# A change to a kernel

A Trainium2 kernel in raw Bass. Each change is traced through the code before it is run; then its result is given, and at the end why.

## The reference

~~~python
import numpy as np
import jax
import jax.numpy as jnp
def _softmax(x, axis=-1):
    return jax.nn.softmax(x, axis=axis)
def _gelu(x):
    return jax.nn.gelu(x, approximate=True)
def _silu(x):
    return jax.nn.silu(x)
def _sigmoid(x):
    return jax.nn.sigmoid(x)
def _layernorm(x, axis=-1, eps=1e-05):
    m = jnp.mean(x, axis=axis, keepdims=True)
    v = jnp.var(x, axis=axis, keepdims=True)
    return (x - m) / jnp.sqrt(v + eps)
def _scatter_add(tgt, idx, src, axis=0):
    return tgt.at[idx].add(src)
def _segment_sum(src, seg, n):
    return jax.ops.segment_sum(src, seg, n)
kernel_name = 'mk_macaron_d1_jaxref_r4_4f53df'
def setup_inputs(seed: int=0):
    np.random.seed(seed)
    _w = jnp.asarray
    def _L0_attn_setup():
        import jax, jax.numpy as jnp
        import numpy as np
        B, S, D, H, R = (8, 256, 256, 8, 32)
        DH = D // H
        def _lowrank(xh, U, V, b):
            t = jnp.einsum('bshd,hrd->bshr', xh, V)
            return jnp.einsum('bshr,hdr->bshd', t, U) + b
        key = jax.random.key(seed)
        ks = jax.random.split(key, 10)
        p = lambda k, shape: jax.random.normal(k, shape, dtype=jnp.float32) * 0.02
        return {'x': jax.random.normal(ks[0], (B, S, D), dtype=jnp.float32), 'Uq': p(ks[1], (H, DH, R)), 'Vq': p(ks[2], (H, R, DH)), 'bq': p(ks[3], (H, DH)), 'Uk': p(ks[4], (H, DH, R)), 'Vk': p(ks[5], (H, R, DH)), 'bk': p(ks[6], (H, DH)), 'Uv': p(ks[7], (H, DH, R)), 'Vv': p(ks[8], (H, R, DH)), 'bv': p(ks[9], (H, DH))}
    _L0_attn_in = _L0_attn_setup()
    def _L0_ffn_setup():
        import math
        import jax, jax.numpy as jnp
        import numpy as np
        B, T, D = (4, 1024, 256)
        H = 16
        HD = D // H
        CAP = int(1024 * 0.125)
        DFF = int(D * 4 * 2 / 3)
        EPS = 1e-06
        def rmsnorm(x, g):
            return x * jax.lax.rsqrt(jnp.mean(x * x, axis=-1, keepdims=True) + EPS) * g
        key = jax.random.key(seed)
        ks = jax.random.split(key, 9)
        s = lambda k, shape: jax.random.normal(k, shape, jnp.float32) * 0.02
        return {'x': jax.random.normal(ks[0], (B, T, D), jnp.float32), 'w_router': s(ks[1], (D,)), 'W_qkv': s(ks[2], (3 * D, D)), 'W_out': s(ks[3], (D, D)), 'g1': jnp.ones((D,), jnp.float32), 'g2': jnp.ones((D,), jnp.float32), 'W1': s(ks[4], (DFF, D)), 'W2': s(ks[5], (DFF, D)), 'W3': s(ks[6], (D, DFF))}
    _L0_ffn_in = _L0_ffn_setup()
    _d = {'L0_attn_x': _L0_attn_in['x'], 'L0_attn_Uq': _L0_attn_in['Uq'], 'L0_attn_Vq': _L0_attn_in['Vq'], 'L0_attn_bq': _L0_attn_in['bq'], 'L0_attn_Uk': _L0_attn_in['Uk'], 'L0_attn_Vk': _L0_attn_in['Vk'], 'L0_attn_bk': _L0_attn_in['bk'], 'L0_attn_Uv': _L0_attn_in['Uv'], 'L0_attn_Vv': _L0_attn_in['Vv'], 'L0_attn_bv': _L0_attn_in['bv'], 'L0_ffn_w_router': _L0_ffn_in['w_router'], 'L0_ffn_W_qkv': _L0_ffn_in['W_qkv'], 'L0_ffn_W_out': _L0_ffn_in['W_out'], 'L0_ffn_g1': _L0_ffn_in['g1'], 'L0_ffn_g2': _L0_ffn_in['g2'], 'L0_ffn_W1': _L0_ffn_in['W1'], 'L0_ffn_W2': _L0_ffn_in['W2'], 'L0_ffn_W3': _L0_ffn_in['W3']}
    _x0 = _d['L0_attn_x']
    _d['L0_attn_x'] = jax.random.normal(jax.random.fold_in(jax.random.key(seed), 1), (8, 2048, 256), dtype=_x0.dtype)
    del _x0
    return _d
def reference(L0_attn_x, L0_attn_Uq, L0_attn_Vq, L0_attn_bq, L0_attn_Uk, L0_attn_Vk, L0_attn_bk, L0_attn_Uv, L0_attn_Vv, L0_attn_bv, L0_ffn_w_router, L0_ffn_W_qkv, L0_ffn_W_out, L0_ffn_g1, L0_ffn_g2, L0_ffn_W1, L0_ffn_W2, L0_ffn_W3):
    def _L0_attn_ref(x, Uq, Vq, bq, Uk, Vk, bk, Uv, Vv, bv):
        import jax, jax.numpy as jnp
        import numpy as np
        B, S, D, H, R = (8, 256, 256, 8, 32)
        DH = D // H
        def _lowrank(xh, U, V, b):
            t = jnp.einsum('bshd,hrd->bshr', xh, V)
            return jnp.einsum('bshr,hdr->bshd', t, U) + b
        b_, s_, _ = x.shape
        xh = x.reshape(b_, s_, H, DH)
        q = _lowrank(xh, Uq, Vq, bq)
        k = _lowrank(xh, Uk, Vk, bk)
        v = _lowrank(xh, Uv, Vv, bv)
        scores = jnp.einsum('bqhd,bkhd->bhqk', q, k) / DH ** 0.5
        attn = jax.nn.softmax(scores, axis=-1)
        out = jnp.einsum('bhqk,bkhd->bqhd', attn, v)
        return out.reshape(b_, s_, D)
    def _L0_ffn_ref(x, w_router, W_qkv, W_out, g1, g2, W1, W2, W3):
        import math
        import jax, jax.numpy as jnp
        import numpy as np
        B, T, D = (4, 1024, 256)
        H = 16
        HD = D // H
        CAP = int(1024 * 0.125)
        DFF = int(D * 4 * 2 / 3)
        EPS = 1e-06
        def rmsnorm(x, g):
            return x * jax.lax.rsqrt(jnp.mean(x * x, axis=-1, keepdims=True) + EPS) * g
        Bq, Tq, Dq = x.shape
        scores = x @ w_router
        _, idx = jax.lax.top_k(scores, CAP)
        x_sel = jnp.take_along_axis(x, idx[:, :, None], axis=1)
        h = rmsnorm(x_sel, g1)
        qkv = (h @ W_qkv.T).reshape(Bq, CAP, 3, H, HD)
        q, k, v = jnp.moveaxis(qkv, 2, 0)
        att = jnp.einsum('bqhd,bkhd->bhqk', q, k) / math.sqrt(HD)
        mask = jnp.triu(jnp.ones((CAP, CAP), bool), 1)
        att = jnp.where(mask, -jnp.inf, att)
        att = jax.nn.softmax(att, axis=-1)
        o = jnp.einsum('bhqk,bkhd->bqhd', att, v).reshape(Bq, CAP, Dq)
        x_attn = o @ W_out.T
        h2 = rmsnorm(x_sel + x_attn, g2)
        x_ff = jax.nn.silu(h2 @ W1.T) * (h2 @ W2.T) @ W3.T
        x_proc = x_sel + x_attn + x_ff
        out = x.at[jnp.arange(Bq)[:, None], idx].set(x_proc)
        return out
    x = L0_attn_x
    x = x + 0.5 * _L0_ffn_ref(_layernorm(x, axis=-1), L0_ffn_w_router, L0_ffn_W_qkv, L0_ffn_W_out, L0_ffn_g1, L0_ffn_g2, L0_ffn_W1, L0_ffn_W2, L0_ffn_W3)
    x = x + _L0_attn_ref(_layernorm(x, axis=-1), L0_attn_Uq, L0_attn_Vq, L0_attn_bq, L0_attn_Uk, L0_attn_Vk, L0_attn_bk, L0_attn_Uv, L0_attn_Vv, L0_attn_bv)
    x = x + 0.5 * _L0_ffn_ref(_layernorm(x, axis=-1), L0_ffn_w_router, L0_ffn_W_qkv, L0_ffn_W_out, L0_ffn_g1, L0_ffn_g2, L0_ffn_W1, L0_ffn_W2, L0_ffn_W3)
    return x
_drawn_inputs = setup_inputs
def setup_inputs(seed=0):
    import zlib
    import numpy as np
    out = dict(_drawn_inputs(seed))
    spreads = {'L0_ffn_g1': (1.0, 0.6), 'L0_ffn_g2': (1.0, 0.6)}
    factors = {'L0_attn_Uq': 8.0,
     'L0_attn_Vq': 8.0,
     'L0_attn_bq': 8.0,
     'L0_attn_Uk': 8.0,
     'L0_attn_Vk': 8.0,
     'L0_attn_Uv': 8.0,
     'L0_attn_Vv': 8.0,
     'L0_attn_bv': 4.111,
     'L0_ffn_w_router': 8.0,
     'L0_ffn_W_qkv': 8.0,
     'L0_ffn_W_out': 8.0,
     'L0_ffn_W1': 8.0,
     'L0_ffn_W2': 8.0,
     'L0_ffn_W3': 8.0}
    for name, (base, spread) in spreads.items():
        noise = np.random.default_rng([zlib.crc32(name.encode()), seed]).standard_normal(out[name].shape)
        drawn = base * np.exp(spread * noise) if base else spread * noise
        out[name] = jnp.asarray(drawn.astype(out[name].dtype))
    for name, factor in factors.items():
        out[name] = (out[name] * factor).astype(out[name].dtype)
    return out
~~~

## The kernel

This version passes the check below. Parts that the changes do not touch are left out, as marked.

~~~python
from contextlib import ExitStack, contextmanager
import concourse.bass as bass
from concourse import mybir
P = 128
F32 = mybir.dt.float32
F32R = mybir.dt.float32r
U32 = mybir.dt.uint32
I32 = mybir.dt.int32
ALU = mybir.AluOpType
ACT = mybir.ActivationFunctionType
AX = mybir.AxisListType
B, S, D = 8, 2048, 256
T = S // P
H, DH = 8, 32
HG = P // DH
NG = H // HG
CAP = 128
FH, FD = 16, 16
DFF = 682
DFF_HALF = DFF // 2
DFF_TILES = (DFF + P - 1) // P
LN_EPS = 1e-5
RMS_EPS = 1e-6
LOWEST = -3.0e38
class Chain:
    def __init__(self, engine, semaphore, base=0):
        self.engine, self.semaphore, self.base, self.n = engine, semaphore, base, 0
    def step(self, instruction):
        self.n += 1
        instruction.then_inc(self.semaphore, 1)
        self.engine.wait_ge(self.semaphore, self.base + self.n)
        return instruction
@contextmanager
def cleared_semaphores(nc):
    used = []
    yield used
    nc.clear_and_free_semaphores(used)
    nc.all_engine_barrier()
def score_pass(nc, tag, x, add, w_router, y, scores):
    adding = add is not None
    with ExitStack() as ctx:
        used = ctx.enter_context(cleared_semaphores(nc))
        def sb(name, shape, dt=F32):
            return ctx.enter_context(nc.sbuf_tensor(f"{tag}_{name}", shape, dt))
        def sem(name):
            handle = nc.alloc_semaphore(f"{tag}_{name}")
            used.append(handle)
            return handle
        xb = sb("x", [P, 2, T, D])
        ab = sb("add", [P, 2, T, D]) if adding else None
        yb = sb("y", [P, 2, T, D])
        w = sb("w", [P, D])
# ... lines 53 to 60 left out
        pt = ctx.enter_context(nc.psum_tensor(f"{tag}_pt", [P, P], F32))
# ... lines 62 to 82 left out
            def load(i, k):
                b = 2 * i + k
                src = x[bass.ds(b * S, S), :].rearrange("(t p) d -> p t d", p=P)
                sp.dma_start(xb[:, k], src).then_inc(x_in[k], 16)
                if adding:
                    src = add[bass.ds(b * S, S), :].rearrange("(t p) d -> p t d", p=P)
                    sp.dma_start(ab[:, k], src).then_inc(a_in[k], 16)
# ... lines 90 to 96 left out
        @block.gpsimd
        def _(pool):
            nc.gpsimd.memset(ones[:], 1.0).then_inc(id_ready, 1)
            pool.wait_ge(id_ready, 1)
            nc.gpsimd.affine_select(out=ident[:], in_=ones[:], compare_op=ALU.is_equal, fill=0.0, base=0,
                                    pattern=[[-1, P]], channel_multiplier=1).then_inc(id_ready, 1)
            if adding:
                with pool.Fori(0, B // 2) as i:
                    for k in range(2):
                        pool.wait_ge(x_in[k], i * 16 + 16)
                        pool.wait_ge(a_in[k], i * 16 + 16)
                        for q in range(4):
                            t4 = slice(4 * q, 4 * q + 4)
# ... lines 110 to 176 left out
        def _(pe):
            pe.wait_ge(id_ready, 2)
            pe.wait_ge(scores_done, B)
            nc.tensor.transpose(pt[:], sall[:].rearrange("p b t -> p (b t)"), ident[:]).then_inc(transposed, 1)
def pick_tokens(nc, tag, scores, picked):
    with ExitStack() as ctx:
        used = ctx.enter_context(cleared_semaphores(nc))
        def sb(name, shape, dt=F32):
            return ctx.enter_context(nc.sbuf_tensor(f"{tag}_{name}", shape, dt))
        def sem(name):
            handle = nc.alloc_semaphore(f"{tag}_{name}")
            used.append(handle)
            return handle
# ... lines 190 to 197 left out
        pt = ctx.enter_context(nc.psum_tensor(f"{tag}_pt", [P, B], F32))
# ... lines 199 to 206 left out
        def _(sp):
            sp.dma_start(sc[:], scores.rearrange("(b t) p -> b (t p)", b=B)).then_inc(loaded, 16)
        @block.gpsimd
        def _(pool):
            nc.gpsimd.memset(ones[:], 1.0).then_inc(consts, 1)
            nc.gpsimd.iota(first_row_i[:], pattern=[[S, B]], base=0, channel_multiplier=0).then_inc(consts, 1)
            pool.wait_ge(consts, 2)
            nc.gpsimd.affine_select(out=ident[:], in_=ones[:], compare_op=ALU.is_equal, fill=0.0, base=0,
                                    pattern=[[-1, B]], channel_multiplier=1).then_inc(consts, 1)
            nc.gpsimd.tensor_copy(first_row[:], first_row_i[:]).then_inc(consts, 1)
# ... lines 217 to 232 left out
        def _(pe):
            pe.wait_ge(consts, 4)
            pe.wait_ge(indices_done, 1)
            nc.tensor.transpose(pt[:], indexf[:], ident[:]).then_inc(transposed, 1)
def routed_ffn(nc, tag, x, add, picked, w_qkvT, w_outT, g1, g2, w1T, w2T, w3T, y):
    adding = add is not None
    NB = 4
    ROUNDS = B // NB
    NC = D // P
    PAIRS = P // (2 * FD)
    GH = P // FD
    with ExitStack() as ctx:
        used = ctx.enter_context(cleared_semaphores(nc))
        def sb(name, shape, dt=F32):
            return ctx.enter_context(nc.sbuf_tensor(f"{tag}_{name}", shape, dt))
        def sem(name):
            handle = nc.alloc_semaphore(f"{tag}_{name}")
            used.append(handle)
            return handle
# ... lines 252 to 264 left out
        xs = sb("xs", [P, NB, D])
        ads = sb("ads", [P, NB, D]) if adding else None
        chosen = sb("chosen", [P, NB], U32)
        stats = sb("stats", [P, NB, 6])
# ... lines 269 to 289 left out
        ps = ctx.enter_context(nc.psum_tensor(f"{tag}_ps", [P, 8, 512], F32))
# ... lines 291 to 340 left out
        BANK_H = 4
        BANK_K, BANK_Q = 4, 6
        BANK_V = 0
        BANK_S = 0
        BANK_PT = 4
        BANK_O = 6
        BANK_W = 0
        BANK_H2 = 2
        def bank_up(s):
            return 4 * ((s + 1) % 2)
        block = ctx.enter_context(nc.Block())
        @block.sync
        def _(sp):
            sp.dma_start(wqkv[:], w_qkvT.rearrange("(c p) n -> p c n", p=P)).then_inc(weights_in, 16)
            sp.dma_start(wout[:], w_outT.rearrange("(c p) n -> p c n", p=P)).then_inc(weights_in, 16)
            sp.dma_start(w1[:], w1T.rearrange("(c p) n -> p c n", p=P)).then_inc(weights_in, 16)
            sp.dma_start(w2[:], w2T.rearrange("(c p) n -> p c n", p=P)).then_inc(weights_in, 16)
            full = DFF // P
            sp.dma_start(w3[:, 0:full, :], w3T[0:full * P, :].rearrange("(c p) n -> p c n", p=P)
                         ).then_inc(weights_in, 16)
            sp.dma_start(w3[0:DFF - full * P, full, :], w3T[full * P:DFF, :]).then_inc(weights_in, 16)
            sp.dma_start(gain[:, 0, :], g1).then_inc(weights_in, 16)
            sp.dma_start(gain[:, 1, :], g2).then_inc(weights_in, 16)
        WEIGHTS = 8 * 16
        @block.gpsimd
        def _(pool):
            own = Chain(pool, consts)
            own.step(nc.gpsimd.memset(ones[:], 1.0))
            own.step(nc.gpsimd.memset(zeros[:], 0.0))
# ... lines 370 to 373 left out
            nc.gpsimd.affine_select(out=head_half[:], in_=ones[:, 0:GH], compare_op=ALU.is_ge, fill=0.0, base=0,
                                    pattern=[[-FD, GH]], channel_multiplier=1).then_inc(consts, 1)
            pool.wait_ge(consts, 5)
            nc.gpsimd.affine_select(out=head_of[:], in_=head_half[:], compare_op=ALU.is_ge, fill=0.0, base=FD - 1,
                                    pattern=[[FD, GH]], channel_multiplier=-1).then_inc(consts, 1)
            with pool.Fori(0, ROUNDS) as i:
                def at(s):
                    return i * NB + s + 1
                pool.wait_ge(row_done, i * NB)
                nc.gpsimd.tensor_copy(chosen[:], picked[:, bass.ds(i * NB, NB)]).then_inc(chosen_done, 1)
                pool.wait_ge(chosen_done, i + 1)
                pool.sem_inc(gather_turn, 1)
                for s in range(NB):
                    index = chosen[:, s:s + 1]
# ... lines 388 to 394 left out
                if adding:
                    for s in range(NB):
                        pool.wait_ge(x_in[s], i * 32 + 32)
                        nc.gpsimd.tensor_tensor(xs[:, s, :], xs[:, s, :], ads[:, s, :],
                                                ALU.add).then_inc(rows_ready, 1)
                def shift(s):
                    pool.wait_ge(max_done, at(s))
                    nc.gpsimd.tensor_tensor(att[:, s], att[:, s], rowmax[:, s].unsqueeze(2).to_broadcast([P, FH, P]),
                                            ALU.subtract).then_inc(shifted_done, 1)
                def normalize(s):
                    pool.wait_ge(recip_done, at(s))
                    nc.gpsimd.tensor_tensor(att[:, s], att[:, s], rowsum[:, s].unsqueeze(2).to_broadcast([P, FH, P]),
                                            ALU.mult).then_inc(probs_done, 1)
# ... lines 408 to 412 left out
                for s in range(NB):
                    pool.wait_ge(row_done, at(s))
                    pool.sem_inc(scatter_turn, 1)
                    index = chosen[:, s:s + 1]
                    nc.gpsimd.indirect_dma_start(
                        out=y, out_offset=bass.IndirectOffsetOnAxis(ap=index, axis=0), in_=row[:, s, :],
                        in_offset=None).then_inc(row_out, 16)
                    pool.wait_ge(row_out, at(s) * 16)
        @block.vector
        def _(dve):
# ... lines 423 to 427 left out
            with dve.Fori(0, ROUNDS) as i:
                own = Chain(dve, dve_own, i * ROUND_STEPS + 1)
                def at(s):
                    return i * NB + s + 1
                def c(n):
                    return sm[:, n, :]
                def newton(r, var, scratch, out, done):
                    own.step(nc.vector.tensor_tensor(c(scratch), c(r), c(r), ALU.mult))
                    own.step(nc.vector.tensor_tensor(c(scratch), c(scratch), c(var), ALU.mult))
                    own.step(nc.vector.tensor_scalar(c(scratch), c(scratch), -0.5, 1.5, ALU.mult, ALU.add))
                    nc.vector.tensor_tensor(c(out), c(r), c(scratch), ALU.mult).then_inc(done, 1)
                    dve.wait_ge(done, i + 1)
                for s in range(NB):
                    if adding:
                        dve.wait_ge(rows_ready, at(s))
                    else:
                        dve.wait_ge(x_in[s], i * 16 + 16)
                    last = nc.vector.bn_stats(stats[:, s, :], xs[:, s, :])
# ... lines 446 to 500 left out
                def gate(s):
                    u = bank_up(s)
                    dve.wait_ge(tanh_done, at(s))
                    own.step(nc.vector.scalar_tensor_tensor(
                        act1[:, s % 2].rearrange("p (n f) -> p n f", n=2), sig[:, s % 2].rearrange("p (n f) -> p n f", n=2),
                        1.0, ps[:, u:u + 2, 0:DFF_HALF], ALU.add, ALU.mult))
                    if s >= 2:
                        dve.wait_ge(gated_turned, at(s - 2))
                    nc.vector.scalar_tensor_tensor(
                        gated[:, s % 2].rearrange("p (n f) -> p n f", n=2), act1[:, s % 2].rearrange("p (n f) -> p n f", n=2),
                        0.5, ps[:, u + 2:u + 4, 0:DFF_HALF], ALU.mult, ALU.mult).then_inc(gated_done, 1)
                def final_row(s):
                    u = bank_up(s)
                    dve.wait_ge(down_done, at(s))
                    own.step(nc.vector.tensor_tensor(proc[:, s, :], ps[:, u + 2, 0:D], xr[:, s, :], ALU.add))
                    nc.vector.scalar_tensor_tensor(row[:, s, :], proc[:, s, :], 0.5, xs[:, s, :],
                                                   ALU.mult, ALU.add).then_inc(row_done, 1)
# ... lines 518 to 528 left out
                def at(s):
                    return i * NB + s + 1
# ... lines 531 to 572 left out
                def tanh(s):
                    act.wait_ge(up_done, at(s))
                    u = bank_up(s)
                    if s >= 2:
                        act.wait_ge(gated_done, at(s - 2))
                    nc.scalar.activation(sig[:, s % 2].rearrange("p (n f) -> p n f", n=2), ps[:, u:u + 2, 0:DFF_HALF],
                                         ACT.Tanh, scale=0.5).then_inc(tanh_done, 1)
                def copy_gatedT(s):
                    u = bank_up(s)
                    act.wait_ge(gated_turned, at(s))
                    if s >= 2:
                        act.wait_ge(down_done, at(s - 2))
                    nc.scalar.copy(gatedT[:, s % 2, 0:4, :].rearrange("p a t -> p (a t)"), ps[:, u, :])
                    nc.scalar.copy(gatedT[:, s % 2, 4, :], ps[:, u + 1, 0:P])
                    nc.scalar.copy(gatedT[0:DFF - 5 * P, s % 2, 5, :], ps[0:DFF - 5 * P, u + 1, P:2 * P]
                                   ).then_inc(gatedT_done, 1)
# ... lines 589 to 599 left out
                def at(s):
                    return i * NB + s + 1
# ... lines 602 to 668 left out
                def up(s):
                    u = bank_up(s)
                    if s >= 2:
                        pe.wait_ge(row_done, at(s - 2))
                    for w, bank in ((w1, u), (w2, u + 2)):
                        for n in range(2):
                            for c in range(NC):
                                last = nc.tensor.matmul(ps[:, bank + n, 0:DFF_HALF], hT[:, c, s, :],
                                                        w[:, c, n * DFF_HALF:(n + 1) * DFF_HALF], start=(c == 0),
                                                        stop=(c == NC - 1))
                    last.then_inc(up_done, 1)
# ... lines 680 to 699 left out
ROUND_STEPS = 48
def project(nc, tag, x, lowrank, biases, v_bias, qk, v_dram):
    with ExitStack() as ctx:
        used = ctx.enter_context(cleared_semaphores(nc))
        def sb(name, shape, dt=F32):
            return ctx.enter_context(nc.sbuf_tensor(f"{tag}_{name}", shape, dt))
        def sem(name):
            handle = nc.alloc_semaphore(f"{tag}_{name}")
            used.append(handle)
            return handle
        NQ = 4
        TQ = T // NQ
# ... lines 712 to 725 left out
        pT = ctx.enter_context(nc.psum_tensor(f"{tag}_pT", [P, NG, 512], F32))
        pqk = ctx.enter_context(nc.psum_tensor(f"{tag}_pqk", [P, 2 * NG, 512], F32))
        pv = ctx.enter_context(nc.psum_tensor(f"{tag}_pv", [P, 2, 512], F32))
# ... lines 729 to 750 left out
        FACTORS = 2 * 3 * H * 16 + 3 * 16
        OWN = 10
        block = ctx.enter_context(nc.Block())
        @block.gpsimd
        def _(pool):
            nc.gpsimd.memset(ones[:], 1.0).then_inc(consts, 1)
            pool.wait_ge(consts, 1)
            nc.gpsimd.affine_select(out=ident[:], in_=ones[:], compare_op=ALU.is_equal, fill=0.0, base=0,
                                    pattern=[[-1, P]], channel_multiplier=1).then_inc(consts, 1)
# ... lines 760 to 770 left out
            def load(i, k):
                src = x[bass.ds((i * 2 + k) * S, S), :].rearrange("(t p) d -> p t d", p=P)
                sp.dma_start(xb[:, k], src).then_inc(x_in[k], 16)
            def store(i, k, n):
                at = (i * 2 + k) * NQ + n + 1
                tok = slice(n * TQ * P, (n + 1) * TQ * P)
                dst = qk[bass.ds(i * 2 + k, 1)].rearrange("a part g c s -> part c (a g) s")
                sp.wait_ge(hi_done, at * 4)
                sp.dma_start(dst[0, :, :, tok], hi[:, n % 2].bitcast(F32)).then_inc(hi_out[n % 2], 16)
                sp.wait_ge(lo_done, at * 4)
                sp.dma_start(dst[1, :, :, tok], lo[:, n % 2].bitcast(F32)).then_inc(lo_out[n % 2], 16)
                sp.wait_ge(v_copied, at * 2)
                sp.dma_start(v_dram[bass.ds((i * 2 + k) * S + n * TQ * P, TQ * P), :]
                             .rearrange("(t p) d -> p t d", p=P), v[:, n % 2]).then_inc(v_out[n % 2], 16)
# ... lines 785 to 797 left out
        def _(dve):
# ... lines 799 to 803 left out
            with dve.Fori(0, B // 2) as i:
                for k in range(2):
# ... lines 806 to 828 left out
                    for n in range(NQ):
                        at = b * NQ + n
                        dve.wait_ge(hi_done, at * 4)
                        if n >= 2:
                            dve.wait_ge(lo_out[n % 2], (i * 2 + k) * 32 + (n // 2) * 16)
                            dve.wait_ge(v_out[n % 2], (i * 2 + k) * 32 + (n // 2) * 16)
                        else:
                            dve.wait_ge(lo_out[n % 2], (i * 2 + k) * 32)
                            dve.wait_ge(v_out[n % 2], (i * 2 + k) * 32)
# ... lines 838 to 857 left out
                    def normal(n):
                        for t in range(n * TQ, (n + 1) * TQ):
                            nc.scalar.activation(xb[:, k, t, :], xb[:, k, t, :], ACT.Identity,
                                                 scale=sm[:, 6, t:t + 1], bias=sm[:, 7, t:t + 1]).then_inc(xh_done, 1)
# ... lines 862 to 875 left out
        def _(pe):
# ... lines 877 to 885 left out
            with pe.Fori(0, B // 2) as i:
                for k in range(2):
                    b = i * 2 + k
                    def turn(n):
                        for t in range(TQ):
                            if t == 0 or n == 0:
                                pe.wait_ge(xh_done, b * T + n * TQ + TQ)
                            for g in range(NG):
                                last = nc.tensor.transpose(pT[:, g, t * P:(t + 1) * P],
                                                           xb[:, k, n * TQ + t, g * P:(g + 1) * P], ident[:])
                        last.then_inc(turned, 1)
                    turn(0)
                    for n in range(NQ):
                        at = b * NQ + n
                        pe.wait_ge(xT_copied, at * NG + NG)
                        if n + 1 < NQ:
                            turn(n + 1)
                        for m in range(2 * NG):
                            pe.wait_ge(lo_done, (at - 1) * 4 + m + 1) if n > 0 else pe.wait_ge(lo_done, at * 4)
                            nc.tensor.matmul(pqk[:, m, :], w[:, m // NG, m % NG, :], xT[:, n % 2, m % NG, :],
                                             start=True, stop=True).then_inc(qk_done, 1)
                        pe.wait_ge(v_copied, at * 2)
                        for t in range(TQ):
                            for g in range(NG):
                                last = nc.tensor.matmul(pv[:, t // 2, (t % 2) * D + g * P:(t % 2) * D + (g + 1) * P],
                                                        xT[:, n % 2, g, t * P:(t + 1) * P], w[:, 2, g, :],
                                                        start=True, stop=True)
                        last.then_inc(v_done, 1)
def attend(nc, tag, qk, v_dram, out):
    UQ = 512
    NU = S // UQ
    NC = S // P
    QT = UQ // P
    TILES = NC * HG
    BU = NG * NU
    STACK = 3 * DH
    RING = 4 * HG
    PV_LAG = 6
    LEAD = 4 * NC // HG
    NQB = 4
    pool_chunks = [c for c in range(NC) if SUMMED_BY[c] == "P"]
    dve_chunks = [c for c in range(NC) if SUMMED_BY[c] == "D"]
    raw_chunks = [c for c in range(NC) if SUMMED_BY[c] == "R"]
    SCALE = float(DH) ** -0.5
    with ExitStack() as ctx:
        used = ctx.enter_context(cleared_semaphores(nc))
        def sb(name, shape, dt=F32):
            return ctx.enter_context(nc.sbuf_tensor(f"{tag}_{name}", shape, dt))
        def psum(name, shape):
            return ctx.enter_context(nc.psum_tensor(f"{tag}_{name}", shape, F32))
        def sem(name):
            handle = nc.alloc_semaphore(f"{tag}_{name}")
            used.append(handle)
            return handle
        qs = sb("qs", [STACK + 1, NQB, HG, UQ], F32R)
        ks = sb("ks", [STACK + 1, NG, HG, S], F32R)
        v = sb("v", [P, NG, NC, P])
        probs = sb("probs", [P, RING, UQ])
        pool_sum = sb("pool_sum", [P, 2, HG, UQ])
        dve_sum = sb("dve_sum", [P, 2, HG, UQ])
        part_max = sb("part_max", [P, HG, QT, 2])
        neg_max = sb("neg_max", [P, HG, QT])
        max_row = sb("max_row", [QT, HG, P], F32R)
        ones = sb("ones", [P, P])
        ident = sb("ident", [P, P])
        oT = sb("oT", [P, UQ])
        zT = sb("zT", [P, UQ])
        rz = sb("rz", [P, QT, HG])
        o = sb("o", [P, 2, QT, HG, DH])
        ps_max = psum("ps_max", [P, 2, 2, 512])
        ps_s = psum("ps_s", [P, 2, UQ])
        ps_acc = psum("ps_acc", [P, UQ])
        ps_misc = psum("ps_misc", [P, 512])
        load_turn = sem("load_turn")
        consts = sem("consts")
        ones_row = sem("ones_row")
        q_in = [sem(f"q_in{n}") for n in range(NQB)]
        k_in = [sem(f"k_in{n}") for n in range(NG)]
        v_in = [sem(f"v_in{n}") for n in range(NG)]
        max_scores = sem("max_scores")
        part_max_done = sem("part_max_done")
        neg_max_done = sem("neg_max_done")
        max_turned = sem("max_turned")
        max_row_done = sem("max_row_done")
        max_in = [sem(f"max_in{h}") for h in range(HG)]
        scores = sem("scores")
        exp_done = sem("exp_done")
        pv_done = sem("pv_done")
        pool_added = sem("pool_added")
        dve_added = sem("dve_added")
        z_done = sem("z_done")
        oT_done = sem("oT_done")
        zT_done = sem("zT_done")
# ... lines 979 to 987 left out
        def _(sp):
            def load_q(b, un):
                g, u, k = un // NU, un % NU, un % NQB
                src = qk[bass.ds(b, 1)].rearrange("a part g (h d) s -> part g d (a h) s", h=HG)
                cols = slice(u * UQ, (u + 1) * UQ)
                for r, part in enumerate((0, 1, 0)):
                    sp.dma_start(qs[r * DH:(r + 1) * DH, k].bitcast(F32), src[part, g, :, :, cols]
                                 ).then_inc(q_in[k], 16)
            def load_kv(b, g):
                src = qk[bass.ds(b, 1)].rearrange("a part g (h d) s -> part g d (a h) s", h=HG)
                for r, part in enumerate((0, 0, 1)):
                    sp.dma_start(ks[r * DH:(r + 1) * DH, g].bitcast(F32), src[part, NG + g]).then_inc(k_in[g], 16)
                sp.dma_start(v[:, g], v_dram[bass.ds(b * S, S), g * P:(g + 1) * P]
                             .rearrange("(c p) d -> p c d", p=P)).then_inc(v_in[g], 16)
            def max_rows(b, un):
                n = b * BU + un + 1
                for h in range(HG):
                    sp.wait_ge(max_row_done, n * HG + h + 1)
                    sp.dma_start(qs[STACK:STACK + 1, (un + 1) % NQB, h, :].bitcast(F32)
                                 .rearrange("a (t q) -> a t q", t=QT),
                                 max_row[:, h, :].bitcast(F32)).then_inc(max_in[h], 16)
# ... lines 1009 to 1014 left out
            def batch(b, after):
                for un in range(BU):
                    sp.wait_ge(scores, (b * BU + un) * TILES)
                    sp.sem_inc(load_turn, 1)
                    ahead = un + 3
                    load_q(b if ahead < BU else after, ahead % BU)
                    if un == NU:
                        sp.wait_ge(pv_done, (b * BU + un) * TILES)
                        sp.sem_inc(load_turn, 1)
                        load_kv(after, 0)
                    max_rows(b, un)
                sp.wait_ge(pv_done, (b + 1) * BU * TILES)
                sp.sem_inc(load_turn, 1)
                load_kv(after, 1)
            with sp.Fori(0, B - 1) as b:
                batch(b, b + 1)
            batch(B - 1, 0)
            for k in range(NQB):
                units = [u for u in range(B * BU + 3) if u % NQB == k]
                sp.wait_ge(q_in[k], len(units) * 48)
            for g in range(NG):
                sp.wait_ge(k_in[g], (B + 1) * 48)
                sp.wait_ge(v_in[g], (B + 1) * 16)
            for h in range(HG):
                sp.wait_ge(max_in[h], (B * BU + 1) * 16)
        @block.gpsimd
        def _(pool):
            nc.gpsimd.memset(ones[:], 1.0).then_inc(consts, 1)
            pool.wait_ge(consts, 1)
            nc.gpsimd.affine_select(out=ident[:], in_=ones[:], compare_op=ALU.is_equal, fill=0.0, base=0,
                                    pattern=[[-1, P]], channel_multiplier=1).then_inc(consts, 1)
            with pool.Fori(0, B) as b:
                for un in range(BU):
                    unit = b * BU + un
                    acc = pool_sum[:, un % 2]
                    for n, c in enumerate(pool_chunks[1:]):
                        for h in range(HG):
                            j = c * HG + h
                            pool.wait_ge(exp_done, unit * TILES + j + 1)
                            if n == 0:
                                if un >= 2:
                                    pool.wait_ge(z_done, unit - 1)
                                else:
                                    pool.wait_ge(z_done, b * BU)
                                first = probs[:, (pool_chunks[0] * HG + h) % RING]
                            else:
                                pool.wait_ge(pool_added, unit * adds_pool + (n - 1) * HG + h + 1)
                                first = acc[:, h]
                            nc.gpsimd.tensor_tensor(acc[:, h], first, probs[:, j % RING], ALU.add
                                                    ).then_inc(pool_added, 1)
        @block.vector
        def _(dve):
            nc.vector.memset(ks[STACK:STACK + 1].bitcast(F32), 1.0).then_inc(ones_row, 1)
            def part_max_of(unit, m):
                h, t, half = m // (2 * QT), m // 2 % QT, m % 2
                if m % (2 * QT) == 0:
                    dve.wait_ge(neg_max_done, (unit - 1) * HG + h + 1) if not isinstance(unit, int) or unit > 0 else None
                dve.wait_ge(max_scores, (unit * TILES // 2 if isinstance(unit, int) else unit * (TILES // 2)) + m + 1)
                nc.vector.reduce_max(part_max[:, h, t, half:half + 1], ps_max[:, m % 2], AX.XY
                                     ).then_inc(part_max_done, 1)
                if m % (2 * QT) == 2 * QT - 1:
                    dve.wait_ge(part_max_done, unit * (TILES // 2) + m + 1)
                    if not isinstance(unit, int) or unit > 0:
                        dve.wait_ge(max_turned, (unit - 1) * HG + h + 1)
                    nc.vector.tensor_reduce(neg_max[:, h], part_max[:, h], AX.X, ALU.max, negate=True
                                            ).then_inc(neg_max_done, 1)
            for m in range(TILES // 2):
                part_max_of(0, m)
            for m in range(LEAD // 2):
                part_max_of(1, m)
            with dve.Fori(0, B) as b:
                for un in range(BU):
                    unit = b * BU + un
                    def add(c, h):
                        j = c * HG + h
                        acc = dve_sum[:, un % 2, h]
                        dve.wait_ge(exp_done, unit * TILES + j + 1)
                        k = dve_chunks.index(c) - 1
                        if k == 0:
                            if un >= 2:
                                dve.wait_ge(z_done, unit - 1)
                            else:
                                dve.wait_ge(z_done, b * BU)
                            first = probs[:, (dve_chunks[0] * HG + h) % RING]
                        else:
                            dve.wait_ge(dve_added, unit * adds_dve + (k - 1) * HG + h + 1)
                            first = acc
                        nc.vector.tensor_tensor(acc, first, probs[:, j % RING], ALU.add).then_inc(dve_added, 1)
                    def invert(prev):
                        dve.wait_ge(z_turned, prev + 1)
                        dve.wait_ge(o_done, prev)
                        nc.vector.reciprocal(rz[:], ps_misc[:].rearrange("p (t h d) -> p t h d", t=QT, h=HG)[:, :, :, 0]
                                             ).then_inc(rz_done, 1)
                    def normalize(prev, k):
                        dve.wait_ge(rz_done, prev + 1)
                        dve.wait_ge(o_turned, prev + 1)
                        if k >= 2:
                            dve.wait_ge(o_out[k % 2], b * BU * 8 + (k // 2) * 16)
                        else:
                            dve.wait_ge(o_out[k % 2], b * BU * 8)
                        nc.vector.tensor_tensor(
                            o[:, k % 2], ps_misc[:].rearrange("p (t h d) -> p t h d", t=QT, h=HG),
                            rz[:].unsqueeze(3).to_broadcast([P, QT, HG, DH]), ALU.mult).then_inc(o_done, 1)
                    for j in range(TILES):
                        if j % 2 == 1:
                            m = (j + LEAD) // 2
                            if m < TILES // 2:
                                part_max_of(unit + 1, m)
                            else:
                                part_max_of(unit + 2, m - TILES // 2)
                        if un > 0 and j == CLOSE_AT + 5:
                            invert(unit - 1)
                        if un > 0 and j == CLOSE_AT + 9:
                            normalize(unit - 1, un - 1)
                        c, h = divmod(j - 4, HG)
                        if c in dve_chunks[1:]:
                            add(c, h)
                    for j in range(TILES, TILES + 4):
                        c, h = divmod(j - 4, HG)
                        if c in dve_chunks[1:]:
                            add(c, h)
                invert(b * BU + BU - 1)
                normalize(b * BU + BU - 1, BU - 1)
        @block.scalar
        def _(act):
            def row_of_max(unit, h):
                act.wait_ge(max_turned, unit * HG + h + 1)
                act.wait_ge(max_in[h], unit * 16)
                nc.scalar.copy(max_row[:, h, :], ps_misc[0:QT, 0:P]).then_inc(max_row_done, 1)
            for h in range(HG):
                row_of_max(0, h)
            with act.Fori(0, B) as b:
                for un in range(BU):
                    unit = b * BU + un
                    def free(j):
                        act.wait_ge(pv_done, unit * TILES + j - RING + 1)
                        c, h = divmod(j - RING, HG)
                        before = 1 if c < 0 else 0
                        c %= NC
                        if c in pool_chunks:
                            n = max(pool_chunks.index(c), 1)
                            act.wait_ge(pool_added, (unit - before) * adds_pool + (n - 1) * HG + h + 1)
                        elif c in dve_chunks:
                            n = max(dve_chunks.index(c), 1)
                            act.wait_ge(dve_added, (unit - before) * adds_dve + (n - 1) * HG + h + 1)
                        else:
                            act.wait_ge(z_done, unit + 1 - before)
                    def copy_acc(n):
                        act.wait_ge(pv_done, n * TILES)
                        act.wait_ge(o_turned, n - 1)
                        nc.scalar.copy(oT[:], ps_acc[:]).then_inc(oT_done, 1)
                    def copy_z(n):
                        act.wait_ge(z_done, n)
                        act.wait_ge(z_turned, n - 1)
                        nc.scalar.copy(zT[:], ps_misc[:]).then_inc(zT_done, 1)
                    def store(n, k):
                        g, u = k // NU, k % NU
                        act.wait_ge(o_done, n)
                        act.dma_start(out[bass.ds(b * S + u * UQ, UQ), g * P:(g + 1) * P]
                                      .rearrange("(t p) c -> p t c", p=P),
                                      o[:, k % 2].rearrange("p t h d -> p t (h d)")).then_inc(o_out[k % 2], 16)
                    for j in range(TILES):
                        act.wait_ge(scores, unit * TILES + j + 1)
                        if un > 0 or j >= RING:
                            free(j)
                        elif j == 0:
                            act.wait_ge(z_done, unit)
                        nc.scalar.activation(probs[:, j % RING], ps_s[:, j % 2], ACT.Exp, scale=SCALE
                                             ).then_inc(exp_done, 1)
                        if un > 0:
                            if j == PV_LAG:
                                copy_acc(unit)
                            if j == CLOSE_AT + 2:
                                copy_z(unit)
                            if j == CLOSE_AT + 14:
                                store(unit, un - 1)
                        if j in MAX_AT:
# ... lines 1192 to 1198 left out
        def _(pe):
            def score_for_max(unit, un, m):
                h, t, c = m // (4 * QT), m // 4 % QT, m % 4
                g = un % BU // NU
                if m % 2 == 0:
                    p = unit * (TILES // 2) + m // 2
                    if not (isinstance(unit, int) and p < 2):
                        pe.wait_ge(part_max_done, p - 1)
                last = nc.tensor.matmul(ps_max[:, m // 2 % 2, m % 2], qs[0:STACK, un % NQB, h, t * P:(t + 1) * P],
                                        ks[0:STACK, g, h, c * 512:(c + 1) * 512], start=True, stop=True)
                if m % 2 == 1:
                    last.then_inc(max_scores, 1)
            def turn_max(unit, h, first=False):
                pe.wait_ge(neg_max_done, unit * HG + h + 1)
                nc.tensor.transpose(ps_misc[0:QT, 0:P], neg_max[:, h], ident[:]).then_inc(max_turned, 1)
            pe.wait_ge(consts, 2)
            pe.wait_ge(ones_row, 1)
            pe.wait_ge(q_in[0], 48)
            pe.wait_ge(k_in[0], 48)
            for m in range(TILES):
                score_for_max(0, 0, m)
            pe.wait_ge(q_in[1], 48)
            for h in range(HG):
                if h > 0:
                    pe.wait_ge(max_row_done, h)
                turn_max(0, h)
            for m in range(LEAD):
                score_for_max(1, 1, m)
            with pe.Fori(0, B) as b:
                for un in range(BU):
                    unit = b * BU + un
                    g, u = un // NU, un % NU
                    def pv(n, k, j):
                        c, h = divmod(j, HG)
                        pe.wait_ge(exp_done, n * TILES + j + 1)
                        if j == 0:
                            pe.wait_ge(oT_done, n)
                        nc.tensor.matmul(ps_acc[h * DH:(h + 1) * DH, :], v[:, k // NU, c, h * DH:(h + 1) * DH],
                                         probs[:, j % RING], start=(c == 0), stop=(c == NC - 1)).then_inc(pv_done, 1)
                    def sum_keys(n, k):
                        pe.wait_ge(pool_added, n * adds_pool + adds_pool)
                        pe.wait_ge(dve_added, n * adds_dve + adds_dve)
                        parts = [pool_sum[:, k % 2], dve_sum[:, k % 2]]
                        count = len(parts) + len(raw_chunks)
                        for i in range(count):
                            for h in range(HG):
                                if i < len(parts):
                                    src = parts[i][:, h]
                                else:
                                    src = probs[:, (raw_chunks[i - len(parts)] * HG + h) % RING]
                                last = nc.tensor.matmul(ps_misc[h * DH:(h + 1) * DH, :], ones[:, 0:DH], src,
                                                        start=(i == 0), stop=(i == count - 1))
                        last.then_inc(z_done, 1)
                    def turn_z(n):
                        pe.wait_ge(zT_done, n)
                        for t in range(QT):
                            last = nc.tensor.transpose(ps_misc[:, t * P:(t + 1) * P], zT[:, t * P:(t + 1) * P], ident[:])
                        last.then_inc(z_turned, 1)
                    def turn_o(n):
                        pe.wait_ge(rz_done, n)
                        pe.wait_ge(oT_done, n)
                        for t in range(QT):
                            last = nc.tensor.transpose(ps_misc[:, t * P:(t + 1) * P], oT[:, t * P:(t + 1) * P], ident[:])
                        last.then_inc(o_turned, 1)
                    if u == 0:
                        pe.wait_ge(v_in[g], b * 16 + 16)
                    pvs = []
                    for j in range(TILES):
                        c, h = divmod(j, HG)
                        if j < HG:
                            pe.wait_ge(max_in[h], unit * 16 + 16)
                        pe.wait_ge(exp_done, unit * TILES + j - 1) if j > 1 or un > 0 else pe.wait_ge(exp_done, unit * TILES)
                        nc.tensor.matmul(ps_s[:, j % 2], ks[:, g, h, c * P:(c + 1) * P], qs[:, un % NQB, h, :],
                                         start=True, stop=True).then_inc(scores, 1)
                        m = j + LEAD
                        if m == TILES:
                            k2 = (un + 2) % NQB
                            n2 = un + 2
                            pe.wait_ge(q_in[k2], (b * (BU // NQB) + n2 // NQB + 1) * 48)
                            if n2 % NU == 0:
                                pe.wait_ge(k_in[n2 // NU % NG], (b + n2 // BU + 1) * 48)
                        if m < TILES:
                            score_for_max(unit + 1, un + 1, m)
                        else:
                            score_for_max(unit + 2, un + 2, m - TILES)
                        if j >= PV_LAG:
                            pv(unit, un, j - PV_LAG)
                        elif un > 0:
                            pv(unit - 1, un - 1, TILES - PV_LAG + j)
                        if un > 0:
                            if j == CLOSE_AT:
                                pe.wait_ge(max_row_done, unit * HG + HG)
                                sum_keys(unit - 1, un - 1)
                            if j == CLOSE_AT + 4:
                                turn_z(unit)
                            if j == CLOSE_AT + 7:
                                turn_o(unit)
                        if j in MAX_AT:
                            i = MAX_AT.index(j)
                            if i == 0:
                                pe.wait_ge(o_done, unit)
                            else:
                                pe.wait_ge(max_row_done, (unit + 1) * HG + i)
                            turn_max(unit + 1, i)
                for j in range(TILES - PV_LAG, TILES):
                    pv(b * BU + BU - 1, BU - 1, j)
                pe.wait_ge(max_row_done, (b * BU + BU) * HG + HG)
                sum_keys(b * BU + BU - 1, BU - 1)
                turn_z(b * BU + BU)
                turn_o(b * BU + BU)
SUMMED_BY = "PPDPPDPPPDPPPPDR"
CLOSE_AT = 10
MAX_AT = (26, 30, 36, 54)
def macaron_block(nc, x, qU, qVt, qb, kU, kVt, kb, vU, vVt, vb, w_router, w_qkvT, w_outT, g1, g2, w1T, w2T, w3T,
                  out):
    after_ffn = nc.dram_tensor("after_ffn", [B * S, D], F32).ap()
    attention = nc.dram_tensor("attention", [B * S, D], F32).ap()
    scores = nc.dram_tensor("router_scores", [P, P], F32).ap()
    qk = nc.dram_tensor("qk_parts", [B, 2, 2 * NG, P, S], F32).ap()
    v_dram = nc.dram_tensor("v_tokens", [B * S, D], F32).ap()
    ffn_weights = (w_qkvT, w_outT, g1, g2, w1T, w2T, w3T)
    with nc.sbuf_tensor("picked", [P, B], U32) as picked:
        score_pass(nc, "s1", x, None, w_router, after_ffn, scores)
        pick_tokens(nc, "t1", scores, picked[:])
        routed_ffn(nc, "f1", x, None, picked[:], *ffn_weights, after_ffn)
        project(nc, "pr", after_ffn, [(qU, qVt), (kU, kVt), (vU, vVt)], [qb, kb], vb, qk, v_dram)
        attend(nc, "at", qk, v_dram, attention)
        score_pass(nc, "s2", after_ffn, attention, w_router, out, scores)
        pick_tokens(nc, "t2", scores, picked[:])
        routed_ffn(nc, "f2", after_ffn, attention, picked[:], *ffn_weights, out)
def kernel(L0_attn_x, L0_attn_Uq, L0_attn_Vq, L0_attn_bq, L0_attn_Uk, L0_attn_Vk, L0_attn_bk, L0_attn_Uv, L0_attn_Vv,
           L0_attn_bv, L0_ffn_w_router, L0_ffn_W_qkv, L0_ffn_W_out, L0_ffn_g1, L0_ffn_g2, L0_ffn_W1, L0_ffn_W2,
           L0_ffn_W3):
    import numpy as np
    import concourse.bacc as bacc
    from concourse.bass_utils import run_bass_kernel_spmd
    def columns(a):
        return np.ascontiguousarray(np.asarray(a).reshape(-1, P).T)
    def turned(a):
        return np.ascontiguousarray(np.swapaxes(np.asarray(a), -1, -2))
    arrays = {
        "x": np.ascontiguousarray(np.asarray(L0_attn_x).reshape(B * S, D)),
        "qU": turned(L0_attn_Uq), "qV": np.ascontiguousarray(L0_attn_Vq), "qb": columns(L0_attn_bq),
        "kU": turned(L0_attn_Uk), "kV": np.ascontiguousarray(L0_attn_Vk), "kb": columns(L0_attn_bk),
        "vU": turned(L0_attn_Uv), "vV": np.ascontiguousarray(L0_attn_Vv),
# ... lines 1344 to 1350 left out
    args = [nc.dram_tensor(f"in_{n}", a.shape, mybir.dt.from_np(a.dtype), kind="ExternalInput").ap()
            for n, a in arrays.items()]
    out = nc.dram_tensor("out", [B * S, D], F32, kind="ExternalOutput").ap()
# ... lines 1354 to 1357 left out
~~~

## The check

Each version is built for the chip and then run in the instruction-level simulator with its race detector on. The run must end, and the outputs must be finite and agree with the reference within bounds. A version can fail by a data race, a semaphore race, a deadlock, NaN or inf, wrong values, a read of memory that it has not written, or a refusal by the build. The simulator fills memory that was never written with NaN and refuses most reads of bytes that still belong to an earlier tile.

## Change 1, to the kernel above

~~~diff
--- before.py
+++ after.py
@@ -919,7 +919,7 @@
     TILES = NC * HG
     BU = NG * NU
     STACK = 3 * DH
-    RING = 4 * HG
+    RING = 5 * HG
     PV_LAG = 6
     LEAD = 4 * NC // HG
     NQB = 4
@@ -1306,7 +1306,7 @@
                 sum_keys(b * BU + BU - 1, BU - 1)
                 turn_z(b * BU + BU)
                 turn_o(b * BU + BU)
-SUMMED_BY = "PPDPPDPPPDPPPPDR"
+SUMMED_BY = "PPDPPDPPPDPPDPRR"
 CLOSE_AT = 10
 MAX_AT = (26, 30, 36, 54)
 def macaron_block(nc, x, qU, qVt, qb, kU, kVt, kb, vU, vVt, vb, w_router, w_qkvT, w_outT, g1, g2, w1T, w2T, w3T,
~~~

### Trace

1. The diff in order.
   - `RING = 4 * HG` becomes `5 * HG`: 16 to 20 slots of `probs`. It reaches each `% RING`, the `j >= RING` test and `free(j)`.
   - `SUMMED_BY` goes from `PPDPPDPPPDPPPPDR` to `PPDPPDPPPDPPDPRR`: chunk 12 moves from Pool to DVE, and chunk 14 from DVE to raw. Pool gets 0,1,3,4,6,7,8,10,11,13 (10), DVE gets 2,5,9,12 (4), raw gets 14,15 (2).

2. Space, in bytes per partition: `qs` 32768, `ks` 65536, `v` 16384, `probs` 20*2048 = 40960, the two sums 32768, `oT` and `zT` 4096, `o` 4096, `max_row` 2048, `ones` and `ident` 1024, small tiles 256, `picked` 32. The total is 199968. The Trainium skill gives about 208 KiB (212992) usable on trn2, so about 13 KB remain. PSUM is unchanged.

3. Counts. `adds_pool` and `adds_dve` are set in omitted lines. From the loops Pool makes 9*4 = 36 adds per unit and DVE 3*4 = 12. DVE's count is as before and Pool's falls by 4. `sum_keys` forms `count` = 2+2 = 4, with start at i=0 and stop at i=3: consistent.

4. Does `free` name the right tile inside one unit? Tile 20 goes to slot 0 and waits `pv_done` >= unit*64+1 and, for chunk 0, the Pool add of chunk 1, which also reads chunk 0. Tile 28 goes to slot 8 and waits the DVE add of chunk 5 that reads chunk 2 as `first`. Tile 60 goes to slot 0, which holds tile 40, and waits `pv_done` >= unit*64+41. All match.

5. Does it match across units? `j` restarts at 0 each unit, and TILES = 64. Formerly 64 % 16 = 0, so tile j of a new unit landed on old tile 48+j, the tile named by j-16. Now 64 % 20 = 4: slots 0..3 last held old tiles 60..63, slots 4..19 old tiles 44..59.
   `free(j)` names old tile 44+j. For j=4..19 the real occupant is 40+j, whose summing wait came at `free(j-4)` on the same queue. Those slots are covered.

6. For j=0..3 the occupant is tile 60+j. At un=1, j=0, `free(0)` waits `pv_done` >= 64-20+1 = 45. Then divmod(-20, 4) gives c=-5, h=0, so c becomes 11, a Pool chunk, and the other wait is the unit 0 add of chunk 11. Neither covers tile 60. `activation(probs[:, 0], ...)` therefore may overwrite tile 60 of unit 0.

7. Has PE read tile 60 by then? With `PV_LAG = 6`, unit 0 issues `pv` through tile 57. Tile 60 is issued by `pv(unit - 1, un - 1, TILES - PV_LAG + j)` at j=2 of unit 1. Earlier in that iteration PE executes `pe.wait_ge(exp_done, unit * TILES + j - 1)`, which is 65. The 65th exp is unit 1 tile 0, the overwrite of slot 0. Tiles 61, 62, 63 at j=3,4,5 follow waits for 66, 67, 68. So each late `pv` reads the next unit's chunk 0 weight against old chunk 15 of `v`, on every schedule.

8. `sum_keys(unit - 1, un - 1)` runs at j=10. Raw chunk 14 reads slots 56%20..59%20 = 16..19, still intact because exp tiles 16..19 wait `z_done` >= unit through chunk 15. Raw chunk 15 reads slots 0..3, which hold new tiles 0..3. The denominator also takes foreign weights.

9. Is this a race rather than wrong data? The overwriting exp precedes the reads through `exp_done`. The next write of slot 0, exp tile 20, follows `free(12)`'s `z_done` >= unit, and also `free(20)`'s `pv_done` >= unit*64+1, which is past old tiles 60..63. Both sides are ordered.

10. Can it hang? Exp tile 12 waits `z_done` for the old unit, given by `sum_keys` at PE j=10, before score 12. That needs old Pool and DVE adds and `max_row_done`, all due from the old unit. No cycle appears. At un=0, `z_done` >= unit covers the first tiles, since the batch tail finishes PV and sums first; hence only units 0..6 of each batch are damaged.

11. Does the damage show? All weights are finite exponentials and the denominator remains positive, so no NaN follows. One sixteenth of the keys, for seven of eight units, carries another query block's weights. That alters `attention`, and through it the second top-k, where a flipped token rewrites a whole row. The bounds are not printed, which leaves a little doubt.

12. Weighing: space, counts, ordering and progress close. The certain fault is slots 0..3 being reused at each unit boundary because 20 does not divide 64. The forecast is finite wrong values.

Verdict before the run: it gives wrong values (chance of passing: 4 in 100).

### Result

The version gave wrong values.

~~~text
output 0 (8, 2048, 256): relative error 2.570e-01 (under 2e-2 is asked for); farthest at (2, 155, 186): 100.15631103515625 for 0.9599829316139221
~~~

## Trying a fix

Steps 5 to 8 found it. The relative error 2.570e-01 against 2e-2, farthest at (2, 155, 186), fits their tiles 60 to 63 overwritten because 64 % 20 = 4. A repair must run the ring through each batch at all seven `probs` indices, which makes `free`'s `j - RING` name the occupant.

~~~diff
--- before.py
+++ after.py
@@ -1057,9 +1057,9 @@
                                 else:
                                     pool.wait_ge(z_done, b * BU)
-                                first = probs[:, (pool_chunks[0] * HG + h) % RING]
+                                first = probs[:, (un * TILES + pool_chunks[0] * HG + h) % RING]
                             else:
                                 pool.wait_ge(pool_added, unit * adds_pool + (n - 1) * HG + h + 1)
                                 first = acc[:, h]
-                            nc.gpsimd.tensor_tensor(acc[:, h], first, probs[:, j % RING], ALU.add
+                            nc.gpsimd.tensor_tensor(acc[:, h], first, probs[:, (un * TILES + j) % RING], ALU.add
                                                     ).then_inc(pool_added, 1)
         @block.vector
@@ -1096,9 +1096,9 @@
                             else:
                                 dve.wait_ge(z_done, b * BU)
-                            first = probs[:, (dve_chunks[0] * HG + h) % RING]
+                            first = probs[:, (un * TILES + dve_chunks[0] * HG + h) % RING]
                         else:
                             dve.wait_ge(dve_added, unit * adds_dve + (k - 1) * HG + h + 1)
                             first = acc
-                        nc.vector.tensor_tensor(acc, first, probs[:, j % RING], ALU.add).then_inc(dve_added, 1)
+                        nc.vector.tensor_tensor(acc, first, probs[:, (un * TILES + j) % RING], ALU.add).then_inc(dve_added, 1)
                     def invert(prev):
                         dve.wait_ge(z_turned, prev + 1)
@@ -1180,5 +1180,5 @@
                         elif j == 0:
                             act.wait_ge(z_done, unit)
-                        nc.scalar.activation(probs[:, j % RING], ps_s[:, j % 2], ACT.Exp, scale=SCALE
+                        nc.scalar.activation(probs[:, (un * TILES + j) % RING], ps_s[:, j % 2], ACT.Exp, scale=SCALE
                                              ).then_inc(exp_done, 1)
                         if un > 0:
@@ -1235,5 +1235,5 @@
                             pe.wait_ge(oT_done, n)
                         nc.tensor.matmul(ps_acc[h * DH:(h + 1) * DH, :], v[:, k // NU, c, h * DH:(h + 1) * DH],
-                                         probs[:, j % RING], start=(c == 0), stop=(c == NC - 1)).then_inc(pv_done, 1)
+                                         probs[:, (k * TILES + j) % RING], start=(c == 0), stop=(c == NC - 1)).then_inc(pv_done, 1)
                     def sum_keys(n, k):
                         pe.wait_ge(pool_added, n * adds_pool + adds_pool)
@@ -1246,5 +1246,5 @@
                                     src = parts[i][:, h]
                                 else:
-                                    src = probs[:, (raw_chunks[i - len(parts)] * HG + h) % RING]
+                                    src = probs[:, (k * TILES + raw_chunks[i - len(parts)] * HG + h) % RING]
                                 last = nc.tensor.matmul(ps_misc[h * DH:(h + 1) * DH, :], ones[:, 0:DH], src,
                                                         start=(i == 0), stop=(i == count - 1))
~~~

Tile j of a later unit now lands on old tile 44+j, exactly what `free(j)` waits for; raw tiles 56 to 63 meet new tiles 12 to 19, which wait on `z_done`. The late `pv` calls use their own `k`. At `un` = 0 the slots start again at 0, behind the drained batch. No wait, count or space total changes. The remaining risk is an unseen `probs` use in left-out lines or a hidden second fault. Chance of passing: 93 in 100.

The patched version passed the check.

The pass confirms that batch-wide indices let `free(j)` name each occupant; the patched version was not run on a chip. The patch cures the fault, with no wait added and both lines of the change kept. "A repair must run the ring through each batch" is too strong: with restarting indices, a depth dividing 64 would align too. Left-out lines remained only a stated risk. The seven edits were tested together, none alone.

## Why change 1 failed

The rule comes from the code: `free(j)` names tile `j - RING`, counted on into the previous unit, so the slot index has to count the same way. While the index restarts each unit, that holds for the first `RING` tiles only if `RING` divides `TILES`. Before the change 64 % 16 = 0 protected these lines. A chip would be harmed too, since the program's own waits put the overwrite before the late reads.

The trace in hindsight. The forecast was right. Steps 5 to 8 decided it, and they hold: the boundary remainder, the misnamed tile, the PE wait that puts the overwrite before the read, and the raw chunk summed from reused slots. The recount agrees: 199968 bytes, 36 Pool and 12 DVE adds, and seven damaged units of eight.

Step 3 rested on left-out lines for `adds_pool` and `adds_dve`. Step 11's doubt about the bounds is settled by the result. Its flipped second top-k is a likely reading of 100.156 beside 0.960, but the message does not show it. The result reported wrong values and no race or deadlock, in line with steps 9 and 10. The patched version kept the new depth and the new `SUMMED_BY` and passed, so the space, the counts and the new split were sound.

To carry over. When a ring's depth changes while its slot index restarts every unit, check that the depth divides the tiles per unit; otherwise work out which old tile really holds each of the first slots, and whether the reuse wait names that tile and its last readers.
